# A change to a kernel

A Trainium2 kernel in raw Bass. Each change is traced through the code before it is run; then its result is given, and at the end why.

## The inputs

From the reference program:

~~~python
kernel_name = 'mk_pixart_seq_d2_seqx_r4_36a305'
~~~

The reference program's inputs, by name, type and shape:

~~~text
x: float32 [8, 256, 256]
cond_1024: float32 [8, 256]
ctx_768: float32 [8, 120, 192]
L0_xcond_ln1_w: float32 [256]
L0_xcond_ln1_b: float32 [256]
L0_xcond_g1_w: float32 [256, 256]
L0_xcond_g1_b: float32 [256]
L0_xcond_b1_w: float32 [256, 256]
L0_xcond_b1_b: float32 [256]
L0_xcond_ln2_w: float32 [256]
L0_xcond_ln2_b: float32 [256]
L0_xcond_g2_w: float32 [256, 256]
L0_xcond_g2_b: float32 [256]
L0_xcond_b2_w: float32 [256, 256]
L0_xcond_b2_b: float32 [256]
L0_xcond_sa_wq: float32 [256, 1024]
L0_xcond_sa_wkv: float32 [256, 2048]
L0_xcond_sa_wo: float32 [1024, 256]
L0_xcond_sa_bo: float32 [256]
L0_xcond_ca_lnc_w: float32 [192]
L0_xcond_ca_lnc_b: float32 [192]
L0_xcond_ca_wq: float32 [256, 1024]
L0_xcond_ca_wkv: float32 [192, 2048]
L0_xcond_ca_wo: float32 [1024, 256]
L0_xcond_ca_bo: float32 [256]
L0_xcond_ff_w1: float32 [256, 1024]
L0_xcond_ff_b1: float32 [1024]
L0_xcond_ff_w2: float32 [1024, 256]
L0_xcond_ff_b2: float32 [256]
L1_xcond_W_ada: float32 [256, 1536]
L1_xcond_b_ada: float32 [1536]
L1_xcond_W_qkv: float32 [256, 768]
L1_xcond_b_qkv: float32 [768]
L1_xcond_W_proj: float32 [256, 256]
L1_xcond_b_proj: float32 [256]
L1_xcond_W_ctx: float32 [192, 256]
L1_xcond_b_ctx: float32 [256]
L1_xcond_W_q: float32 [256, 256]
L1_xcond_W_k: float32 [256, 256]
L1_xcond_W_v: float32 [256, 256]
L1_xcond_W_out: float32 [256, 256]
L1_xcond_b_out: float32 [256]
L1_xcond_W_fc1: float32 [256, 1024]
L1_xcond_b_fc1: float32 [1024]
L1_xcond_W_fc2: float32 [1024, 256]
L1_xcond_b_fc2: float32 [256]
~~~

## The kernel

This version passes the check below. Parts that the changes do not touch are left out, as marked.

~~~python
from contextlib import ExitStack
import numpy as np
import concourse.bass as bass
from concourse import mybir
F32 = mybir.dt.float32
F16 = mybir.dt.float16
ALU = mybir.AluOpType
ACT = mybir.ActivationFunctionType
AX_X = mybir.AxisListType.X
P = 128
NB, N, D = 8, 256, 256
KD = D // P
TT = N // P
H = 16
NC, DC = 120, 192
TURNS = NB // 2
HI, LO = 0, 1
PARTS = ((HI, HI), (HI, LO), (LO, HI))
W_SCALE = 64.0
P_SCALE = 1024.0
CHUNK = 1024
COLS = {}
def _columns():
    at = 0
    for name, c in (("ln1_w", 2), ("ln1_b", 2), ("ln2_w", 2), ("ln2_b", 2), ("g1_b", 2), ("b1_b", 2),
                    ("g2_b", 2), ("b2_b", 2), ("lnc_w", 2), ("lnc_b", 2), ("ff_b1", 8), ("b_ada", 12),
                    ("b_qk", 4), ("b_ctx", 2), ("b_fc1", 8)):
        COLS[name] = at
        at += c
    return at
NCOLS = _columns()
class Stage:
    def __init__(self, nc, ctx, index, name, kind, coef, eps, DH=0, cross=False, rope=False, gelu=None, order=0):
        self.index, self.name, self.kind, self.coef, self.eps = index, name, kind, coef, eps
        self.cross, self.rope, self.gelu, self.order = cross, rope, gelu, order
        self.att = kind == "att"
        def sem(what):
            return ctx.enter_context(nc.semaphore(f"{name}_{what}"))
        if self.att:
# ... lines 40 to 51 left out
            self.ahead = 2 if cross else 6
            self.NQK = self.M
            self.NV = (2 * self.KT) if DH == 64 else 1
            self.s_ready = sem("s_ready")
            self.max_ready = sem("max_ready")
# ... lines 57 to 65 left out
            self.v_hi = sem("v_hi")
            self.v_ready = sem("v_ready")
            self.vbias = DH == 16 and not cross
            if self.vbias:
                self.v_raw = sem("v_raw")
            self.qk_raw = sem("qk_raw")
            self.qk_out = sem("qk_out")
            if rope:
                self.rope_step = sem("rope_step")
            if cross:
                self.ctx_in = [sem(f"ctx_in{k}") for k in (0, 1)]
                self.chat_ready = sem("chat_ready")
                self.c_f32 = sem("c_f32")
                self.c_hi = sem("c_hi")
                self.cT_ready = sem("cT_ready")
                if rope:
                    self.ctx_stats = sem("ctx_stats")
                    self.ctx_sums = sem("ctx_sums")
# ... lines 84 to 91 left out
    def norms(self):
        return [("next", w, 0) for w in ["LN"] + ["CN"] * self.cross + ["LX"] + ["CX"] * self.cross]
    def inputs(self):
        return [("next", w, j) for w, j in [("LNT", 0)] + [("CT", 0)] * self.cross
                + [("CP", 0)] * (self.cross and not self.rope)
                + ([("QK", j) for j in range(self.NQK)] if self.att else [])]
    def values(self):
        return [("next", "V", j) for j in range(self.NV)] if self.att else []
    def at_time(self, n):
        return [(what, n - lag) for what, lag in (("S", 0), ("T", 2), ("E", 0), ("AV", 4)) if 0 <= n - lag < self.U]
    def head(self):
        return [("next",) + s for n in range(self.ahead) for s in self.at_time(n)] if self.att else []
    def first_steps(self):
        return ([("next", "W", (self, c)) for c in range(self.chunks)] + self.norms() + self.inputs()
                + self.values() + self.head())
    def steps(self, nxt, heavy=None):
        split = [("own", "W", (heavy, c)) for c in range(heavy.chunks)] if heavy else []
        side = nxt.inputs() if nxt else []
        norms = nxt.norms() if nxt else []
        values = nxt.values() if nxt else []
        half = len(norms) // 2
        out = []
        if not self.att:
            out = norms[:half] + [("own", "F1", j) for j in range(2)] + norms[half:]
            out += [("own", "F1", j) for j in range(2, 4)] + side + values + (nxt.head() if nxt else [])
            return out + [("own", "WO", 0)] + split
        follows = nxt.ahead if nxt and nxt.att else 0
        first_side = self.ahead + 2
        slots = max(1, min(len(side), self.U - 1 - first_side))
        first_value = first_side + slots
        value_slots = self.U + 3 - first_value
        end = self.U + max(4, follows)
        due = []
        for n in range(end):
            both = [("own",) + s for s in self.at_time(n)]
            if 0 <= n - self.U < follows:
                both += [("next",) + s for s in nxt.at_time(n - self.U)]
            main = [s for what in ("S", "T", "E") for s in both if s[1] == what]
            products = [s for s in both if s[1] == "AV"]
            if n >= self.ahead:
                out += main
                if n == self.ahead:
                    out += norms[:half]
                if n == self.ahead + 1:
                    out += norms[half:]
                if split:
                    out.append(split.pop(0))
                if first_side <= n < first_side + slots:
                    k = n - first_side
                    out += side[k * len(side) // slots:(k + 1) * len(side) // slots]
                if first_value <= n < first_value + value_slots:
                    k = n - first_value
                    out += values[k * len(values) // value_slots:(k + 1) * len(values) // value_slots]
                while due and due[0][0] <= n:
                    out.append(("own", "OT", due.pop(0)[1]))
                out += products
            if 4 <= n < self.U + 4 and (n - 4) % self.UI == self.UI - 1:
                due.append((n + 2, (n - 4) // self.UI))
        out += [("own", "OT", n) for _, n in due]
        return out + [("own", "WO", 0)] + split
JOBS = ("LNT", "CT", "CP", "QK", "V", "OT", "F1", "WO")
def count_jobs(steps):
    return sum(s[1] in JOBS for s in steps)
def build(nc, x_dram, ctx_dram, condT, cols, ropes, rows, weights, out):
    with ExitStack() as ctx:
        def sb(name, shape, dtype=F32):
            return ctx.enter_context(nc.sbuf_tensor(name, shape, dtype))
        def sem(name):
            return ctx.enter_context(nc.semaphore(name))
        stages = [
            Stage(nc, ctx, 0, "sa0", "att", 0, 1e-5, DH=64, rope=True, order=0),
            Stage(nc, ctx, 1, "ca0", "att", 0, 1e-5, DH=64, cross=True, rope=True, order=1),
            Stage(nc, ctx, 2, "ff0", "ffn", 1, 1e-5, gelu=ACT.Gelu),
            Stage(nc, ctx, 3, "sa1", "att", 2, 1e-6, DH=16, order=2),
            Stage(nc, ctx, 4, "ca1", "att", 3, 1e-6, DH=16, cross=True, order=3),
            Stage(nc, ctx, 5, "ff1", "ffn", 4, 1e-6, gelu=ACT.Gelu_apprx_tanh),
        ]
        xs = [x_dram] + [nc.dram_tensor(f"x_after_{st.name}", [NB, N, D], F32, kind="Internal").ap()
                       for st in stages[:-1]] + [out]
        coef_dram = nc.dram_tensor("coefs", [5, NB, P, 4], F32, kind="Internal").ap()
        WSIZE = 8192
# ... lines 173 to 175 left out
        for st in stages:
            pieces = {}
            for src, k, n, at in weights[st.index].values():
                for kt in range(k):
                    col_, rows_ = at + kt * n, min(P, src.shape[0] - kt * P)
                    pieces.setdefault(col_ // CHUNK, []).append(
                        (col_ % CHUNK, rows_, n, src[kt * P:kt * P + rows_, :]))
            chunks.append([pieces[c] for c in sorted(pieces)])
            st.chunks = len(pieces)
        colsb = sb("colsb", [P, NCOLS])
        condsb = sb("condsb", [P, KD, NB])
# ... lines 187 to 232 left out
        def bank(name):
            return ctx.enter_context(nc.psum_tensor(name, [P, 512], F32))
# ... lines 235 to 266 left out
        def wview(st, name):
            k, n, at = weights[st.index][name][1:4]
            return wsplit[st.index % 2][:, :, at:at + k * n].rearrange("p s (k n) -> p s k n", k=k)
        def vview(t):
            st = t.st
            return vaug[t.par][:, :, 0:st.KT * H * (st.DH + 1)].rearrange("p s (t h d) -> p s t h d", t=st.KT, h=H)
        def kview(t):
            flat = kbd[t.par][:, :, :].rearrange("p h n -> p (h n)")
            return flat[:, 0:H * t.st.NK].rearrange("p (h n) -> p h n", h=H)
        class Batch:
            def __init__(self, st, i, par):
                self.st, self.i, self.par = st, i, par
                self.B = 2 * i + par
                self.G = 2 * i + (par + NB * st.index)
                self.GP = i + TURNS * st.index
        class Jobs:
            def __init__(self, i, per_turn, at):
                self.i, self.per_turn, self.at = i, per_turn, at
            def slot(self):
                j, self.at = self.at, self.at + 1
                return j % 2, self.i * (self.per_turn // 2) + j // 2, self.i * self.per_turn + j + 1
        def chunks_before(st, c):
            return sum(len(x) for x in chunks[:st.index]) + c
        def loads_before(st, c):
            g = chunks_before(st, c)
            flat = [x for stage_chunks in chunks for x in stage_chunks]
            return sum(len(x) for x in flat[g % 2:g:2])
# ... lines 294 to 316 left out
        def _(sp):
# ... lines 318 to 339 left out
            def store_y(t, b):
                sp.wait_ge(y_ready, t.G + 1)
                sp.dma_start(xs[t.st.index + 1][b].rearrange("(t p) d -> p t d", p=P), yt[t.par][:, :, :])\
                    .then_inc(stored[t.par], 16)
# ... lines 344 to 350 left out
            for s, st in enumerate(stages):
# ... lines 352 to 356 left out
                for par in (0, 1):
                    if nxt:
                        load_x(Batch(nxt, 0, par), par)
                    store_y(Batch(st, TURNS - 1, par), NB - 2 + par)
            for par in (0, 1):
                sp.wait_ge(stored[par], 16 * TURNS * len(stages) + 1)
        @block.gpsimd
        def _(pool):
# ... lines 365 to 382 left out
            def blank(st, par):
                t = Batch(st, 0, par)
                g.memset(kbd[par][:, :, :], 0.0)
                for kt in range(st.KT):
                    g.memset(vview(t)[:, HI, kt, :, st.DH], 1.0)
                    last = g.memset(vview(t)[:, LO, kt, :, st.DH], 0.0)
                last.then_inc(kv_blank, 1)
                pool.wait_ge(kv_blank, 2 * st.order + par + 1)
            def enter(st):
                if st.att:
                    if st.index:
                        pool.wait_ge(y_ready, NB * st.index - 1)
                    else:
                        pool.wait_ge(mod_mm, 1)
                    blank(st, 0)
                    if st.index == 0:
                        blank(st, 1)
            def norm_rstd(t):
                pool.wait_ge(ln_sums, t.G + 1)
                g.tensor_tensor(veps[:, :], mv[:, :, 1], epsb[:, t.st.index // 3, :], ALU.add)\
                    .then_inc(ln_veps, 1)
                pool.wait_ge(ln_veps, t.G + 1)
                g.tensor_tensor(rstd[:, :], veps[:, :], halfpow[:, :], ALU.pow).then_inc(ln_rstd, 1)
                pool.wait_ge(x_in[t.par], 32 * (t.GP + 1))
                g.tensor_tensor(xb[t.par][:, :, :], xt[t.par][:, :, :],
                                rowsb[:, t.st.index, :].unsqueeze(1).to_broadcast([P, TT, D]), ALU.add)\
                    .then_inc(xb_ready, 1)
            def ctx_norm_rstd(t):
                st = t.st
                pool.wait_ge(st.ctx_sums, t.B + 1)
                g.tensor_tensor(cveps[0:NC, :], cmv[0:NC, 1:2], epsb[0:NC, 0, 0:1], ALU.add)\
                    .then_inc(st.ctx_veps, 1)
                pool.wait_ge(st.ctx_veps, t.B + 1)
                g.tensor_tensor(crstd[0:NC, :], cveps[0:NC, :], halfpow[0:NC, 0:1], ALU.pow)\
                    .then_inc(st.ctx_rstd, 1)
            def finish_qk(t, j):
                st, B = t.st, t.B
                kv = kview(t)
                if st.rope:
                    half = st.NQK // 2
                    isk = j >= half
                    cols_ = st.NK if isk else N
                    m = 2 * (j % half)
                    view = lambda buf: buf[:, 0:2 * cols_].rearrange("p (m n) -> p m n", m=2)
                    pool.wait_ge(st.qk_raw, B * st.NQK + j + 1)
                    sin = ropesb[:, 3 if isk else 1, 0:cols_].unsqueeze(1).to_broadcast([P, 2, cols_])
                    g.tensor_tensor(view(sh[j % 2]), view(sh[j % 2]), sin, ALU.mult).then_inc(st.rope_step, 1)
                    pool.wait_ge(st.rope_step, B * st.NQK + j + 1)
                    if not isk:
                        g.tensor_tensor(qT[t.par][:, m:m + 2, :], view(t1[j % 2]), view(sh[j % 2]), ALU.add)\
                            .then_inc(st.qk_out, 1)
                    else:
                        for hh in (0, 1):
                            r = slice(64 * hh, 64 * hh + 64)
                            dst = kv[r, 2 * m + hh:2 * m + 4:2, :]
                            last = g.tensor_tensor(dst, view(t1[j % 2])[r], view(sh[j % 2])[r], ALU.add)
                        last.then_inc(st.qk_out, 1)
                        pool.wait_ge(st.qk_out, B * st.NQK + j + 1)
                elif j == 1:
                    pool.wait_ge(st.qk_raw, B * 2 + 2)
                    for m in (0, 1):
                        last = g.tensor_tensor(
                            kv[:, 8 * m:8 * m + 8, :],
                            ksb[:, m, 0:st.NK].unsqueeze(1).to_broadcast([P, 8, st.NK]),
                            headmask[:, :].unsqueeze(2).to_broadcast([P, 8, st.NK]), ALU.mult)
                    last.then_inc(st.qk_out, 1)
            def run(own, nxt, jobs, steps):
                for whose, what, j in steps:
                    if what == "LN":
                        norm_rstd(nxt)
                    elif what == "CN" and nxt.st.rope:
                        ctx_norm_rstd(nxt)
                    elif what == "QK":
                        finish_qk(nxt, j)
                    elif what == "F1":
                        pool.wait_ge(own.st.g_f32, own.B * 4 + j + 1)
# ... lines 459 to 461 left out
            def begin(st):
                if st.att and st.index:
                    pool.wait_ge(y_ready, NB * st.index)
                    blank(st, 1)
            walk(pool, run, enter, begin)
        @block.scalar
        def _(act):
            a = nc.scalar
            def load_chunk(st, c):
                for col_, rows_, n, src in chunks[st.index][c]:
                    act.dma_start(wload[chunks_before(st, c) % 2][0:rows_, col_:col_ + n], src)\
                        .then_inc(w_in[chunks_before(st, c) % 2], 16)
            def begin(st):
                if st.index + 1 < len(stages):
                    nxt = stages[st.index + 1]
                    act.wait_ge(w_ready, chunks_before(nxt, 0))
                    for c in range(2):
                        load_chunk(nxt, c)
            act.wait_ge(blank0, 1)
            for c in range(2):
# ... lines 482 to 487 left out
            def col(name, c, rows_=P):
                return colsb[0:rows_, COLS[name] + c:COLS[name] + c + 1]
            def run(own, nxt, jobs, steps):
                    for whose, what, j in steps:
                        t = own if whose == "own" else nxt
                        st, B = t.st, t.B
                        follows = whose == "next" and own is not None and own.st.att
# ... lines 495 to 498 left out
                        if what == "W":
                            ws, c = j
                            at = chunks_before(ws, c)
                            if 1 <= c < ws.chunks - 1:
                                act.wait_ge(w_ready, at)
                                load_chunk(ws, c + 1)
                            act.wait_ge(w_in[at % 2], 16 * (loads_before(ws, c) + len(chunks[ws.index][c])))
                            a.activation(wsplit[ws.index % 2][:, HI, c * CHUNK:(c + 1) * CHUNK],
                                         wload[at % 2][:, :], ACT.Copy, scale=W_SCALE).then_inc(w_hi, 1)
# ... lines 508 to 517 left out
                        elif what in ("CT", "CP"):
                            act.wait_ge(pj_ready, count)
                            per = 1 if st.rope else 2
                            nth = B * per + (what == "CP") + 1
                            rows_ = P if what == "CP" else DC - P
                            for m, r in ((0, P), (1, rows_)):
                                src = ps[0:r, m * NC:(m + 1) * NC]
                                if what == "CP":
                                    last = a.activation(c32[0:r, m, :], src, ACT.Identity, scale=1 / W_SCALE,
                                                        bias=col("b_ctx", m))
                                elif st.rope:
                                    last = a.activation(c32[0:r, m, :], src, ACT.Identity,
                                                        scale=col("lnc_w", m, r), bias=col("lnc_b", m, r))
# ... lines 531 to 534 left out
                            act.sem_inc(pj_free[k], 1)
                            dst = cT if what == "CP" or st.rope else cRaw
                            a.activation(dst[:, HI, 0, :], c32[:, 0, :], ACT.Copy)
                            a.activation(dst[0:rows_, HI, 1, :], c32[0:rows_, 1, :], ACT.Copy).then_inc(st.c_hi, 1)
                        elif what == "QK" and not st.rope:
                            act.wait_ge(pj_ready, count)
                            for m in (0, 1):
                                if j == 0:
                                    last = a.activation(qT[t.par][:, m, :], pv[:, m, :], ACT.Identity, scale=0.25 / W_SCALE,
                                                        bias=0.0 if st.cross else bq4[:, m:m + 1])
                                else:
                                    if m == 0 and not (isinstance(B, int) and B == 0):
                                        act.wait_ge(st.qk_out, B)
                                    last = a.activation(ksb[:, m, 0:st.NK], ps[:, m * st.NK:(m + 1) * st.NK],
                                                        ACT.Identity, scale=1 / W_SCALE,
                                                        bias=0.0 if st.cross else col("b_qk", 2 + m))
                            last.then_inc(st.qk_raw, 1)
                            act.wait_ge(st.qk_raw, B * 2 + j + 1)
                            act.sem_inc(pj_free[k], 1)
                        elif what == "V":
                            if st.vbias:
                                act.wait_ge(st.v_raw, B + 1)
                                for tt in range(TT):
                                    last = a.activation(vview(t)[:, HI, tt, :, 0:16],
                                                        v32[:, tt, :].rearrange("p (h d) -> p h d", h=H), ACT.Copy)
                            else:
                                act.wait_ge(pj_ready, count)
                                tt, h0, nh = (j // 2, 8 * (j % 2), 8) if st.DH == 64 else (0, 0, H)
                                last = a.activation(vview(t)[0:st.KP, HI, tt, h0:h0 + nh, 0:st.DH],
                                                    ps[0:st.KP, 0:nh * st.DH].rearrange("p (h d) -> p h d", h=nh),
                                                    ACT.Copy, scale=1 / W_SCALE)
                            last.then_inc(st.v_hi, 1)
                        elif what == "E":
                            act.wait_ge(st.max_ready, B * st.U + j + 1)
                            if j >= 2:
                                act.wait_ge(st.pt_ready, B * st.U + j - 1)
                            elif follows:
                                act.wait_ge(own.st.pt_ready, (own.B + 1) * own.st.U + j - 1)
                            for hh in range(st.HU):
                                c = slice(hh * st.NK, (hh + 1) * st.NK)
                                last = a.activation(prob[j % 2][:, c], ps_s[j % 2][:, c], ACT.Exp,
                                                    bias=negmax[j % 2][:, hh:hh + 1])
                            last.then_inc(st.p_ready, 1)
# ... lines 578 to 585 left out
                        elif what == "OT":
                            act.wait_ge(pj_ready, count)
                            g_, tt = j // TT, j % TT
                            a.activation(oT[:, HI, 2 * g_:2 * g_ + 2, tt * P:tt * P + P],
                                         ps[:, 0:256].rearrange("p (f n) -> p f n", f=2), ACT.Copy)\
# ... lines 591 to 604 left out
        def _(dve):
# ... lines 606 to 635 left out
            def norm(t):
                xs_ = xt[t.par]
                dve.wait_ge(x_in[t.par], 32 * (t.GP + 1))
                for tt in range(TT):
                    last = v.bn_stats(stats[:, tt, :], xs_[:, tt, :])
                last.then_inc(ln_stats, 1)
                dve.wait_ge(ln_stats, t.G + 1)
                v.memset(tick[:, :], 0.0)
                for tt in range(TT):
                    last = v.bn_aggr(mv[:, tt, :], stats[:, tt, :])
                last.then_inc(ln_sums, 1)
            def normalise(t):
                xs_ = xt[t.par]
                dve.wait_ge(ln_rstd, t.G + 1)
                if not (isinstance(t.G, int) and t.G == 0):
                    dve.wait_ge(h_ready, t.G)
                for tt in range(TT):
                    last = v.tensor_scalar(xhat[:, tt, :], xs_[:, tt, :], mv[:, tt, 0:1],
                                           rstd[:, tt:tt + 1], ALU.subtract, ALU.mult)
                last.then_inc(xhat_ready, 1)
            def norm_ctx(t):
                st = t.st
                rows_ = ctxt[t.par][0:NC, :]
                dve.wait_ge(st.ctx_in[t.par], 16 * (t.i + 1))
                if st.rope:
                    v.bn_stats(cstats[0:NC, :], rows_).then_inc(st.ctx_stats, 1)
                    dve.wait_ge(st.ctx_stats, t.B + 1)
                    v.memset(tick[:, :], 0.0)
                    v.bn_aggr(cmv[0:NC, :], cstats[0:NC, :]).then_inc(st.ctx_sums, 1)
            def normalise_ctx(t):
                st = t.st
                rows_ = ctxt[t.par][0:NC, :]
                if st.rope:
                    dve.wait_ge(st.ctx_rstd, t.B + 1)
                    v.tensor_scalar(chat[0:NC, :], rows_, cmv[0:NC, 0:1], crstd[0:NC, 0:1],
                                    ALU.subtract, ALU.mult).then_inc(st.chat_ready, 1)
                else:
                    v.tensor_copy(chat[0:NC, :], rows_).then_inc(st.chat_ready, 1)
            def run(own, nxt, jobs, steps):
                    for whose, what, j in steps:
                        t = own if whose == "own" else nxt
                        st, B = t.st, t.B
                        follows = whose == "next" and own is not None and own.st.att
                        if what in JOBS:
                            k, before, count = jobs.slot()
# ... lines 681 to 692 left out
                        elif what in ("CT", "CP"):
                            per = 1 if st.rope else 2
                            dve.wait_ge(st.c_hi, B * per + (what == "CP") + 1)
                            dst, done = (cT, st.cT_ready) if what == "CP" or st.rope else (cRaw, st.c_raw)
                            rows_ = P if what == "CP" else DC - P
                            v.tensor_tensor(dst[:, LO, 0, :], c32[:, 0, :], dst[:, HI, 0, :], ALU.subtract)
                            v.tensor_tensor(dst[0:rows_, LO, 1, :], c32[0:rows_, 1, :], dst[0:rows_, HI, 1, :],
                                            ALU.subtract).then_inc(done, 1)
                        elif what == "OT":
                            dve.wait_ge(st.oT_hi, B * st.NO + j + 1)
                            g_, tt = j // TT, j % TT
                            dst = oT[:, :, 2 * g_:2 * g_ + 2, tt * P:tt * P + P]
                            v.tensor_tensor(dst[:, LO], ps[:, 0:256].rearrange("p (f n) -> p f n", f=2),
                                            dst[:, HI], ALU.subtract).then_inc(st.oT_done, 1)
                            dve.wait_ge(st.oT_done, B * st.NO + j + 1)
                            dve.sem_inc(pj_free[k], 1)
                        elif what == "F1":
                            dve.wait_ge(st.g_hi, B * 4 + j + 1)
                            dst = oT[:, :, 2 * j:2 * j + 2, :]
                            v.tensor_tensor(dst[:, LO], t1[j % 2][:, :].rearrange("p (m n) -> p m n", m=2),
                                            dst[:, HI], ALU.subtract).then_inc(st.g_ready, 1)
                        elif what == "LN":
                            norm(t)
                        elif what == "CN":
                            norm_ctx(t)
                        elif what == "LX":
                            normalise(t)
                        elif what == "CX":
                            normalise_ctx(t)
                        elif what == "QK" and st.rope:
                            half = st.NQK // 2
                            isk = j >= half
                            n = st.NK if isk else N
                            dve.wait_ge(pj_ready, count)
                            if j >= 2:
                                dve.wait_ge(st.qk_out, B * st.NQK + j - 1)
                            cos = ropesb[:, 2 if isk else 0, 0:n].unsqueeze(1).to_broadcast([P, 2, n])
                            v.tensor_tensor(t1[j % 2][:, 0:2 * n].rearrange("p (m n) -> p m n", m=2),
                                            ps[:, 0:2 * n].rearrange("p (m n) -> p m n", m=2), cos, ALU.mult)
                            v.stream_shuffle(sh[j % 2][:, 0:2 * n], ps[:, 0:2 * n], [c ^ 1 for c in range(32)])\
                                .then_inc(st.qk_raw, 1)
                            dve.wait_ge(st.qk_raw, B * st.NQK + j + 1)
                            dve.sem_inc(pj_free[k], 1)
                        elif what == "V":
                            if st.vbias:
                                dve.wait_ge(pj_ready, count)
                                for tt in range(TT):
                                    last = v.scalar_tensor_tensor(v32[:, tt, :], ps[:, tt * D:(tt + 1) * D],
                                                                  1 / W_SCALE, rowsb[:, 6, :], ALU.mult, ALU.add)
                                last.then_inc(st.v_raw, 1)
                                dve.wait_ge(st.v_hi, B + 1)
                                for tt in range(TT):
                                    dst = vview(t)[:, :, tt, :, 0:16]
                                    last = v.tensor_tensor(dst[:, LO], v32[:, tt, :].rearrange("p (h d) -> p h d", h=H),
                                                           dst[:, HI], ALU.subtract)
                            else:
                                dve.wait_ge(st.v_hi, B * st.NV + j + 1)
                                tt, h0, nh = (j // 2, 8 * (j % 2), 8) if st.DH == 64 else (0, 0, H)
                                dst = vview(t)[0:st.KP, :, tt, h0:h0 + nh, 0:st.DH]
                                last = v.scalar_tensor_tensor(
                                    dst[:, LO], ps[0:st.KP, 0:nh * st.DH].rearrange("p (h d) -> p h d", h=nh),
                                    1 / W_SCALE, dst[:, HI], ALU.mult, ALU.subtract)
                            last.then_inc(st.v_ready, 1)
                            dve.wait_ge(st.v_ready, B * st.NV + j + 1)
                            dve.sem_inc(pj_free[k], 1)
                        elif what == "S":
                            dve.wait_ge(st.s_ready, B * st.U + j + 1)
                            if j >= 2:
                                dve.wait_ge(st.p_ready, B * st.U + j - 1)
                            elif follows:
                                dve.wait_ge(own.st.p_ready, (own.B + 1) * own.st.U + j - 1)
                            v.tensor_reduce(negmax[j % 2][:, 0:st.HU],
                                            ps_s[j % 2][:, 0:st.HU * st.NK].rearrange("p (h n) -> p h n", h=st.HU),
                                            AX_X, ALU.max, negate=True).then_inc(st.max_ready, 1)
                        elif what == "T":
                            dve.wait_ge(st.pt_hi, B * st.U + j + 1)
                            dst = probT[j % 4][0:st.KP]
                            v.scalar_tensor_tensor(dst[:, LO], ps_t[j % 2][0:st.KP, :], P_SCALE, dst[:, HI],
                                                   ALU.mult, ALU.subtract).then_inc(st.pt_copied, 1)
                        elif what == "AV" and j % st.UI == st.UI - 1:
                            n = j // st.UI
                            dve.wait_ge(st.av_done, B * st.U + j + 1)
                            w = st.DH + 1
                            o = ps_o[n % 2][:, 0:st.HG * w].rearrange("p (h d) -> p h d", h=st.HG)
                            v.reciprocal(rinv[n % 2][:, 0:st.HG], o[:, :, st.DH]).then_inc(st.rinv_ready, 1)
                            dve.wait_ge(st.rinv_ready, B * st.NO + n + 1)
                            if n >= 2:
                                dve.wait_ge(st.oT_done, B * st.NO + n - 1)
                            v.tensor_tensor(osb[n % 2][:, :].rearrange("p (h d) -> p h d", h=st.HG),
                                            o[:, :, 0:st.DH],
                                            rinv[n % 2][:, 0:st.HG].unsqueeze(2).to_broadcast([P, st.HG, st.DH]),
                                            ALU.mult).then_inc(st.o_ready, 1)
                        elif what == "WO":
                            dve.wait_ge(pj_ready, count)
                            dve.wait_ge(xb_ready, t.G + 1)
                            if True:
                                dve.wait_ge(stored[t.par], 16 * t.GP + 1)
                            v.scalar_tensor_tensor(yt[t.par][:, :, :], ps[:, :].rearrange("p (t d) -> p t d", t=TT),
                                                   1 / W_SCALE, xb[t.par][:, :, :], ALU.mult, ALU.add)\
                                .then_inc(y_ready, 1)
# ... lines 793 to 796 left out
        def _(pe):
            te = nc.tensor
            pe.wait_ge(param_in, 64)
            pe.wait_ge(mod_w_in, 16 * len(weights["mod"]))
            pe.wait_ge(mod_step, 3)
            tile = 0
# ... lines 803 to 815 left out
            def enter(st):
                if st.index:
                    pe.wait_ge(w_ready, chunks_before(st, st.chunks))
            def project(ps_out, lhsT, rhs, rows_):
                todo = [(k, r, a_, b_) for k, r in enumerate(rows_) for a_, b_ in PARTS]
                for n, (k, r, a_, b_) in enumerate(todo):
                    last = te.matmul(ps_out, lhsT(a_, k, r), rhs(b_, k, r), start=(n == 0),
                                     stop=(n == len(todo) - 1))
                return last
            def run(own, nxt, jobs, steps):
                    for whose, what, j in steps:
                        t = own if whose == "own" else nxt
                        st, B = t.st, t.B
                        follows = whose == "next" and own is not None and own.st.att
                        if what in JOBS:
                            k_, before, _count = jobs.slot()
                            ps = ps_j[k_]
                            pv = ps[:, :].rearrange("p (m n) -> p m n", m=2)
                            pe.wait_ge(pj_free[k_], before + 1)
                        if what == "LNT" and st.index == 0 and own is None:
                            pe.wait_ge(w_ready, chunks_before(st, st.chunks))
                        if what == "LNT":
                            pe.wait_ge(xhat_ready, t.G + 1)
                            for f in range(KD):
                                for tt in range(TT):
                                    last = te.transpose(pv[:, f, tt * P:(tt + 1) * P],
                                                        xhat[:, tt, f * P:(f + 1) * P], ident[:, :])
                        elif what == "CT":
                            pe.wait_ge(st.chat_ready, B + 1)
                            te.transpose(ps[:, 0:NC], chat[0:NC, 0:P], ident[0:NC, 0:NC])
                            last = te.transpose(ps[0:64, NC:2 * NC], chat[0:NC, P:DC], ident[0:NC, 0:NC])
                        elif what == "CP":
                            pe.wait_ge(st.c_raw, B + 1)
                            w = wview(st, "wctx")
                            for m in (0, 1):
                                last = project(ps[:, m * NC:(m + 1) * NC],
                                               lambda s, k, r: w[0:r, s, k, m * P:(m + 1) * P],
                                               lambda s, k, r: cRaw[0:r, s, k, :], (P, DC - P))
                        elif what == "QK":
                            half = st.NQK // 2
                            isk = j >= half
                            if j == 0:
                                pe.wait_ge(h_ready, t.G + 1)
                            if j == half and st.cross:
                                pe.wait_ge(st.cT_ready, B + 1)
                            w = wview(st, "wk" if isk else "wq")
                            n = st.NK if isk else N
                            src = cT if isk and st.cross else hT
                            rows_ = (P, DC - P) if isk and st.cross and st.rope else (P, P)
                            for mm in (0, 1):
                                m = 2 * (j % half) + mm
                                last = project(ps[:, mm * n:(mm + 1) * n],
                                               lambda s, k, r: w[0:r, s, k, m * P:(m + 1) * P],
                                               lambda s, k, r: src[0:r, s, k, 0:n], rows_)
                        elif what == "V":
                            w = wview(st, "wv")
                            src = cT if st.cross else hT
                            rows_ = (P, DC - P) if st.cross and st.rope else (P, P)
                            if st.DH == 64:
                                tt, hf = j // 2, j % 2
                                last = project(ps[0:st.KP, :],
                                               lambda s, k, r: src[0:r, s, k, tt * P:tt * P + st.KP],
                                               lambda s, k, r: w[0:r, s, k, hf * 512:(hf + 1) * 512], rows_)
                            else:
                                for tt in range(st.KT):
                                    last = project(ps[0:st.KP, tt * 256:(tt + 1) * 256],
                                                   lambda s, k, r: src[0:r, s, k, tt * P:tt * P + st.KP],
                                                   lambda s, k, r: w[0:r, s, k, :], rows_)
                        elif what == "S":
                            if j == 0:
                                if st.rope:
                                    pe.wait_ge(st.qk_out, (B + 1) * st.NQK)
                                else:
                                    pe.wait_ge(st.qk_raw, (B + 1) * 2)
                                    pe.wait_ge(st.qk_out, B + 1)
                            if j >= 2:
                                pe.wait_ge(st.p_ready, B * st.U + j - 1)
                            elif follows:
                                pe.wait_ge(own.st.p_ready, (own.B + 1) * own.st.U + j - 1)
                            grp, rest = j // (TT * st.UI), j % (TT * st.UI)
                            tt, h0 = rest // st.UI, grp * st.HG + (rest % st.UI) * st.HU
                            kv = kview(t)
                            step = min(st.HU, st.TH)
                            for h in range(h0, h0 + st.HU, step):
                                c = (h - h0) * st.NK
                                last = te.matmul(ps_s[j % 2][:, c:c + step * st.NK],
                                                 qT[t.par][:, h // st.TH, tt * P:(tt + 1) * P],
                                                 kv[:, h:h + step, :], start=True, stop=True)
                            last.then_inc(st.s_ready, 1)
                        elif what == "T":
                            pe.wait_ge(st.p_ready, B * st.U + j + 1)
                            if j >= 2:
                                pe.wait_ge(st.pt_copied, B * st.U + j - 1)
                            elif follows:
                                pe.wait_ge(own.st.pt_copied, (own.B + 1) * own.st.U + j - 1)
                            for blk in range(4):
                                last = te.transpose(ps_t[j % 2][0:st.KP, blk * P:(blk + 1) * P],
                                                    prob[j % 2][:, blk * st.KP:(blk + 1) * st.KP], ident[:, :])
                            last.then_inc(st.pt_ready, 1)
                        elif what == "AV":
                            if j == 0:
                                pe.wait_ge(st.v_ready, (B + 1) * st.NV)
                                pe.wait_ge(kv_blank, 2 * st.order + t.par + 1)
                            pe.wait_ge(st.pt_copied, B * st.U + j + 1)
                            n = j // st.UI
                            if j % st.UI == 0:
                                if n >= 2:
                                    pe.wait_ge(st.o_ready, B * st.NO + n - 1)
                                elif follows:
                                    pe.wait_ge(own.st.o_ready, (own.B + 1) * own.st.NO + n - 1)
                            grp, rest = j // (TT * st.UI), j % (TT * st.UI)
                            w = st.DH + 1
                            for hh in range(st.HU):
                                pos = (rest % st.UI) * st.HU + hh
                                for kt in range(st.KT):
                                    blk = hh * st.KT + kt
                                    for n_part, (pp, vp) in enumerate(PARTS):
                                        last = te.matmul(ps_o[n % 2][:, pos * w:(pos + 1) * w],
                                                         probT[j % 4][0:st.KP, pp, blk * P:(blk + 1) * P],
                                                         vview(t)[0:st.KP, vp, kt, grp * st.HG + pos, :],
                                                         start=(kt == 0 and n_part == 0),
                                                         stop=(kt == st.KT - 1 and n_part == 2))
                            last.then_inc(st.av_done, 1)
                        elif what == "OT":
# ... lines 940 to 943 left out
                        elif what == "F1":
                            if j == 0:
                                pe.wait_ge(h_ready, t.G + 1)
                            w = wview(st, "w1")
                            for mm in (0, 1):
                                m = 2 * j + mm
                                last = project(pv[:, mm, :], lambda s, k, r: w[:, s, k, m * P:(m + 1) * P],
                                               lambda s, k, r: hT[:, s, k, :], (P, P))
                        elif what == "WO":
                            w = wview(st, "wo")
                            if st.att:
                                pe.wait_ge(st.oT_done, (B + 1) * st.NO)
                                kt_n = st.M
                            else:
                                pe.wait_ge(st.g_ready, (B + 1) * 4)
                                kt_n = 8
                            for tt in range(TT):
                                last = project(pv[:, tt, :], lambda s, k, r: oT[:, s, k, tt * P:(tt + 1) * P],
                                               lambda s, k, r: w[:, s, k, :], (P,) * kt_n)
# ... lines 963 to 965 left out
def kernel(**inputs):
# ... lines 967 to 971 left out
    def dram(name, a):
        a = np.ascontiguousarray(a)
        arrays[name] = a
        return nc.dram_tensor(name, a.shape, _mybir.dt.from_np(a.dtype), kind="ExternalInput").ap()
    L0, L1 = "L0_xcond_", "L1_xcond_"
    g = {k: np.asarray(v) for k, v in inputs.items()}
    def columns(v):
        v = np.concatenate([v, np.zeros((-len(v)) % P, v.dtype)])
        return v.reshape(-1, P).T
    qkv_b = g[L1 + "b_qkv"]
# ... lines 982 to 996 left out
    def w(name):
        return dram("in_" + name, g[name])
    def place(*items):
        out, at = {}, 0
        for name, src, n in items:
            k = -(-src.shape[0] // P)
            out[name] = (src, k, n, at)
            at += k * n
        return out
# ... lines 1006 to 1026 left out
    out = nc.dram_tensor("out_0", [NB, N, D], _mybir.dt.float32, kind="ExternalOutput").ap()
# ... lines 1028 to 1031 left out
~~~

## The check

Each version is built for the chip and then run in the instruction-level simulator with its race detector on. The run must end, and the outputs must be finite and agree with the reference within bounds. A version can fail by a data race, a semaphore race, a deadlock, NaN or inf, wrong values, a read of memory that it has not written, or a refusal by the build. The simulator fills memory that was never written with NaN and refuses most reads of bytes that still belong to an earlier tile.

## Change 1, to the kernel above

~~~diff
--- before.py
+++ after.py
@@ -117,9 +117,9 @@
             return out + [("own", "WO", 0)] + split
         follows = nxt.ahead if nxt and nxt.att else 0
         first_side = self.ahead + 2
-        slots = max(1, min(len(side), self.U - 1 - first_side))
+        slots = max(1, min(len(side), self.U + 1 - first_side))
         first_value = first_side + slots
-        value_slots = self.U + 3 - first_value
+        value_slots = max(self.U + 3, first_value + 1) - first_value
         end = self.U + max(4, follows)
         due = []
         for n in range(end):
@@ -419,10 +419,9 @@
                 st, B = t.st, t.B
                 kv = kview(t)
                 if st.rope:
-                    half = st.NQK // 2
-                    isk = j >= half
+                    isk = j % 2
                     cols_ = st.NK if isk else N
-                    m = 2 * (j % half)
+                    m = 2 * (j // 2)
                     view = lambda buf: buf[:, 0:2 * cols_].rearrange("p (m n) -> p m n", m=2)
                     pool.wait_ge(st.qk_raw, B * st.NQK + j + 1)
                     sin = ropesb[:, 3 if isk else 1, 0:cols_].unsqueeze(1).to_broadcast([P, 2, cols_])
@@ -559,7 +558,7 @@
                                                         v32[:, tt, :].rearrange("p (h d) -> p h d", h=H), ACT.Copy)
                             else:
                                 act.wait_ge(pj_ready, count)
-                                tt, h0, nh = (j // 2, 8 * (j % 2), 8) if st.DH == 64 else (0, 0, H)
+                                tt, h0, nh = (j % st.KT, 8 * (j // st.KT), 8) if st.DH == 64 else (0, 0, H)
                                 last = a.activation(vview(t)[0:st.KP, HI, tt, h0:h0 + nh, 0:st.DH],
                                                     ps[0:st.KP, 0:nh * st.DH].rearrange("p (h d) -> p h d", h=nh),
                                                     ACT.Copy, scale=1 / W_SCALE)
@@ -720,11 +719,10 @@
                         elif what == "CX":
                             normalise_ctx(t)
                         elif what == "QK" and st.rope:
-                            half = st.NQK // 2
-                            isk = j >= half
+                            isk = j % 2
                             n = st.NK if isk else N
                             dve.wait_ge(pj_ready, count)
-                            if j >= 2:
+                            if j >= 2 or not (isinstance(B, int) and B == 0):
                                 dve.wait_ge(st.qk_out, B * st.NQK + j - 1)
                             cos = ropesb[:, 2 if isk else 0, 0:n].unsqueeze(1).to_broadcast([P, 2, n])
                             v.tensor_tensor(t1[j % 2][:, 0:2 * n].rearrange("p (m n) -> p m n", m=2),
@@ -747,7 +745,7 @@
                                                            dst[:, HI], ALU.subtract)
                             else:
                                 dve.wait_ge(st.v_hi, B * st.NV + j + 1)
-                                tt, h0, nh = (j // 2, 8 * (j % 2), 8) if st.DH == 64 else (0, 0, H)
+                                tt, h0, nh = (j % st.KT, 8 * (j // st.KT), 8) if st.DH == 64 else (0, 0, H)
                                 dst = vview(t)[0:st.KP, :, tt, h0:h0 + nh, 0:st.DH]
                                 last = v.scalar_tensor_tensor(
                                     dst[:, LO], ps[0:st.KP, 0:nh * st.DH].rearrange("p (h d) -> p h d", h=nh),
@@ -852,18 +850,17 @@
                                                lambda s, k, r: w[0:r, s, k, m * P:(m + 1) * P],
                                                lambda s, k, r: cRaw[0:r, s, k, :], (P, DC - P))
                         elif what == "QK":
-                            half = st.NQK // 2
-                            isk = j >= half
+                            isk = j % 2
                             if j == 0:
                                 pe.wait_ge(h_ready, t.G + 1)
-                            if j == half and st.cross:
+                            if j == 1 and st.cross:
                                 pe.wait_ge(st.cT_ready, B + 1)
                             w = wview(st, "wk" if isk else "wq")
                             n = st.NK if isk else N
                             src = cT if isk and st.cross else hT
                             rows_ = (P, DC - P) if isk and st.cross and st.rope else (P, P)
                             for mm in (0, 1):
-                                m = 2 * (j % half) + mm
+                                m = 2 * (j // 2) + mm
                                 last = project(ps[:, mm * n:(mm + 1) * n],
                                                lambda s, k, r: w[0:r, s, k, m * P:(m + 1) * P],
                                                lambda s, k, r: src[0:r, s, k, 0:n], rows_)
@@ -872,7 +869,7 @@
                             src = cT if st.cross else hT
                             rows_ = (P, DC - P) if st.cross and st.rope else (P, P)
                             if st.DH == 64:
-                                tt, hf = j // 2, j % 2
+                                tt, hf = j % st.KT, j // st.KT
                                 last = project(ps[0:st.KP, :],
                                                lambda s, k, r: src[0:r, s, k, tt * P:tt * P + st.KP],
                                                lambda s, k, r: w[0:r, s, k, hf * 512:(hf + 1) * 512], rows_)
@@ -882,9 +879,9 @@
                                                    lambda s, k, r: src[0:r, s, k, tt * P:tt * P + st.KP],
                                                    lambda s, k, r: w[0:r, s, k, :], rows_)
                         elif what == "S":
-                            if j == 0:
+                            if j % (TT * st.UI) == 0:
                                 if st.rope:
-                                    pe.wait_ge(st.qk_out, (B + 1) * st.NQK)
+                                    pe.wait_ge(st.qk_out, B * st.NQK + 2 * (j // (TT * st.UI)) + 2)
                                 else:
                                     pe.wait_ge(st.qk_raw, (B + 1) * 2)
                                     pe.wait_ge(st.qk_out, B + 1)
@@ -913,8 +910,10 @@
                                                     prob[j % 2][:, blk * st.KP:(blk + 1) * st.KP], ident[:, :])
                             last.then_inc(st.pt_ready, 1)
                         elif what == "AV":
+                            if j % (st.U // 2) == 0:
+                                halves = 2 if st.NV == 1 else 1 + 2 * j // st.U
+                                pe.wait_ge(st.v_ready, B * st.NV + halves * st.NV // 2)
                             if j == 0:
-                                pe.wait_ge(st.v_ready, (B + 1) * st.NV)
                                 pe.wait_ge(kv_blank, 2 * st.order + t.par + 1)
                             pe.wait_ge(st.pt_copied, B * st.U + j + 1)
                             n = j // st.UI
~~~

### Trace

1. The hunks in order.
- `steps`: `slots` is capped at `self.U + 1 - first_side` instead of `self.U - 1 - first_side`. `value_slots` gets a floor of 1.
- Pool `finish_qk`: in rope stages, `isk = j % 2`, `m = 2 * (j // 2)`. Touches `qT`, `kbd`, `t1`, `sh`, `qk_out`.
- ScalarE V: `tt = j % KT`, head half `j // KT`. Touches `vaug`.
- VectorE QK: same `isk`, and the `qk_out` wait now also runs for j = 0, 1 when B is not the integer 0.
- VectorE V: same index change as ScalarE.
- PE QK: `isk = j % 2`, the `cT_ready` wait at j = 1, `m = 2 * (j // 2) + mm`.
- PE V: `tt, hf = j % KT, j // KT`.
- PE S: waits at every head group; rope waits for `B * NQK + 2 * grp + 2`.
- PE AV: `v_ready` waited in two halves.

2. Constants, since lines 40 to 51 are left out. T transposes 4 blocks and AV uses `blk = hh * st.KT + kt`, so HU*KT = 4. Self stages have NK = 256, KT = 2, HU = 2; cross stages have NK = 120, KT = 1, HU = 4. Units cover 16 heads by TT = 2, so U = 16 (self) and 8 (cross). OT handles 256 columns, so HG = 4 at DH = 64 (UI = 2 for sa0, 1 for ca0) and HG = 16 at DH = 16 (UI = 8 for sa1, 4 for ca1). NQK = M is 8 at DH = 64. At DH = 16 it is 2, which agrees with `pe.wait_ge(st.qk_raw, (B + 1) * 2)`.

3. Do the interleaved QK indices agree on every engine? sa0, j = 0: q, m = 0, 1. j = 1: k, m = 0, 1. j = 7: k, m = 6, 7. Pool writes `kv[r, 2 * m + hh:2 * m + 4:2, :]` with m = 6, which is heads 12 to 15. PE, VectorE and Pool share the formula. At DH = 16, j = 1 gives `isk = 1`, m = 0, 1, as before. The mapping is consistent.

4. Does S see its q and k in rope stages? sa0: group = j // 4, heads 4*grp to 4*grp+3, tiles 2*grp and 2*grp+1. The wait is `B * 8 + 2 * grp + 2`: 2 at j = 0, 4 at j = 4, 8 at j = 12. Pool increments `qk_out` once per j in queue order, and the k case waits for its own increment. ca0: group = j // 2, the same tiles. Closed by `2 * (j // (TT * st.UI)) + 2`.

5. Can VectorE overwrite `t1`/`sh` while Pool still reads them? Inside a stage, j = 0 waits for `B * 8 - 1` (old j = 6 finished) and j = 1 for `B * 8` (old j = 7). At ca0's first batch B is the integer 0, so no wait exists, and the own S waits cover less than they used to. Is anything else ordering it? Pool's `finish_qk(own, 7)` ends with `pool.wait_ge(st.qk_out, B * st.NQK + j + 1)`, and only then runs `norm_rstd(nxt)`. VectorE's LX has `dve.wait_ge(ln_rstd, t.G + 1)` at n = 7, and ca0's QK 0 is not reached until n = 10. That `ln_rstd` wait closes the question.

6. V and AV. sa0: V0, V1 are hf = 0, tt = 0, 1; V2, V3 are hf = 1. AV at j = 0 waits for `B * 4 + 2`, and j < 8 uses heads 0 to 7. At j = 8, `halves = 2` gives +4. ca0: NV = 2, waits +1 at j = 0 and +2 at j = 4, where heads 8 and up begin. NV = 1: `2 * 1 // 2 = 1`. The halves match the writers.

7. The new schedule, stage by stage. sa0 to sa0: side = LNT + 8 QK = 9, `first_side = 8`, slots = min(9, 9) = 9, so LNT is at n = 8 and QK7 at n = 16. At n = 16 the list first gets `main`, which holds next S0. It needs QK0 and QK1, emitted at n = 9 and 10. S4 at n = 20 needs QK2, QK3. V comes at n = 17, 18, and next AV0 at n = 20. No inversion here.

8. sa0 to ca0: side = 10, slots = 9; QK0, QK1 are at n = 10, 11, ahead of S0 at n = 16. ca0 to ca0: `first_side = 4`, slots = min(10, 8 + 1 - 4) = 5, two items per n. QK0, QK1 are at n = 5 and QK6, QK7 at n = 8, after next S0 in the list. S0 needs only +2, so it passes. The next S2 needs +4, already emitted. V sits at n = 9, 10.

9. ca0 to sa1: side = LNT, QK0, QK1, slots = 3, n = 4, 5, 6; S0 at n = 8 is later. sa1 to sa1: slots = 3 at n = 8 to 10, unchanged. sa1 to ca1: side = LNT, CT, CP, QK0, QK1 = 5, n = 8 to 12, S0 at n = 16. All ordered.

10. ca1 to ca1. `ahead = 2`, U = 8, `first_side = 4`. Side is LNT, CT, CP, QK0, QK1 (5 items, because `self.cross and not self.rope` adds CP). The old cap was 8 - 1 - 4 = 3, putting QK1 at n = 6. The new cap is 8 + 1 - 4 = 5, so one item each: LNT n = 4, CT n = 5, CP n = 6, QK0 n = 7, QK1 n = 8. Is QK1 still ahead of next S0? At n = 8, `0 <= n - self.U < follows` holds with follows = 2, so `both` contains next S0. `out += main` is executed before `out += side[...]`. The order is therefore S0(next), own T6, E0(next), then QK1(next).

11. Does S0 in a non-rope stage tolerate that? The else branch is unchanged:
`pe.wait_ge(st.qk_raw, (B + 1) * 2)` and `pe.wait_ge(st.qk_out, B + 1)`. For next batch B = 1 this demands `qk_raw >= 4`. Batch 0 gave 2 and QK0 of batch 1 gives the third. The fourth comes from ScalarE's QK j = 1, after `act.wait_ge(pj_ready, count)`, which needs PE's QK1 projection. PE issues that projection after the S0 wait, in its own stream. PE stands at S0 and never reaches QK1.

12. Could another engine supply the missing count? Only the ScalarE QK branch increments `qk_raw` when `st.rope` is false, once per j. ScalarE has E0(next) before QK1 as well, waiting on `max_ready`, which needs VectorE's S0 and so `s_ready` from PE. Pool's `finish_qk` at j = 1 waits for `B * 2 + 2`. All of them depend on the same PE queue. `walk` and `run`'s left-out lines are unseen, but the printed PE branch issues steps in list order. A cycle is certain on every schedule.

13. Does anything fail before stage ca1? The `value_slots` floor never binds for the attention stages traced: 19 against 18 for sa0, 11 against 10 for ca0 and ca1. `kbd` and `vaug` alternate by parity, and PE finishes the older batch's S and AV before the jobs that lead to the new writes. Job order still alternates the two PSUM slots with unchanged counts. Operand shapes and dtypes are unchanged, so no new legality question arises.

14. Weighing. The rope regrouping and half-V waits hold up; the least obvious access, `t1` reuse at ca0's first batch, is ordered through `ln_rstd`. The stretched `slots` cap moves ca1's QK1 behind next S0, whose non-rope wait still requires both projections. The forecast is a deadlock in ca1 with PE stuck on `qk_raw`, and no earlier fault was found.

Verdict before the run: it deadlocks (chance of passing: 4 in 100).

### Result

The version deadlocked.

~~~text
DeadlockException: Deadlock detected!
simulate(): machine quiescent with 7 timeline(s) still parked — deadlock:
  Core 0: PE waits for ACT, ACT waits for PE.
  The program has branches, so an instruction said to be still to come may never run.
  Core 0: PE is stuck at I-15000 (EventSemaphore, just before kernel.py:898): ca1_qk_raw (Sem174) is 3 and must be >= 4. ACT I-4020 (Activation, kernel.py:542) adds 1 on each pass of its loop, and ACT is stuck in that loop at I-4024; 5 more instructions would add to it.
  Core 0: ACT is stuck at I-4024 (EventSemaphore, just before kernel.py:583): ca1_pt_ready (Sem164) is 6 and must be >= 7. PE I-14843 (Matmult, kernel.py:909) adds 1 on each pass of its loop, and PE is stuck in that loop at I-15000; 31 more instructions would add to it.
  Core 0: SP is stuck at I-16404 (FusedRegOps, just before kernel.py:342): y_ready (Sem213) is 32 and must be >= 33. DVE I-7785 (TensorScalarPtr, kernel.py:788) would add 1, but comes 20 instructions after I-7740, where DVE is stuck; 7 more instructions would add to it.
  Core 0: DVE is stuck at I-7740 (RegisterAlu, just before kernel.py:762): ca1_s_ready (Sem161) is 8 and must be >= 9. PE I-14838 (Matmult, kernel.py:898) adds 1 on each pass of its loop, and PE is stuck in that loop at I-15000; 29 more instructions would add to it.
  Core 0: PL is stuck at I-1414 (TensorTensor, kernel.py:443): ca1_qk_raw (Sem174) is 3 and must be >= 4. ACT I-4020 (Activation, kernel.py:542) adds 1 on each pass of its loop, and ACT is stuck in that loop at I-4024; 5 more instructions would add to it.
~~~

## Trying a fix

Steps 10 to 12 found this fault. PE at line 898 is next S0, needing `ca1_qk_raw` 4 of 3; ACT's missing `ca1_pt_ready` 7 is own T6, queued behind S0. `slots` needs its old cap where the next stage is not rope.

~~~diff
--- before.py
+++ after.py
@@ -118,5 +118,5 @@
         follows = nxt.ahead if nxt and nxt.att else 0
         first_side = self.ahead + 2
-        slots = max(1, min(len(side), self.U + 1 - first_side))
+        slots = max(1, min(len(side), self.U + (1 if nxt and nxt.rope else -1) - first_side))
         first_value = first_side + slots
         value_slots = max(self.U + 3, first_value + 1) - first_value
~~~

For ca1 the cap returns to 3, so QK1 is listed at n = 6 and next S0 at n = 8. Other non-rope successors keep their slot counts, since the cap does not bind there. Rope successors keep the stretched cap with their per-group waits. In ca1 the split `v_ready` wait reduces to the old count. The remaining risk is a second fault in ca1 or ff1, or a race that the deadlock hid. Chance of passing: 93 in 100.

The patched version passed the check.

The run confirms that the patched version passes the simulator's check; it was not run on a chip. The patch cures the fault: ca1's QK1 is listed at n = 6, before next S0 at n = 8. It gives up the wider spread only for ca1 feeding itself. A non-rope cap of `self.U - first_side` would list QK0 and QK1 at n = 7, which no run tested. No hunk was tested alone.

## Why change 1 failed

A blocking queue has to list every producer that it feeds before the wait that counts it. The rule comes from PE's in-order `run` list and the non-rope wait for `(B + 1) * 2`. Before the change, `self.U - 1 - first_side` gave ca1 three slots, so QK1 stood at n = 6.

A chip would hang too (not run): the code makes the wait unsatisfiable, and the Trainium skill's page on debugging hangs lists unsatisfiable semaphore waits as a cause.

The trace in hindsight. The forecast was right, and for the reported cause. Steps 10 and 11 decided it and hold. Step 9 is false in one item: no transition from ca0 to sa1 exists, because `stages` puts ff0 between them. From ca0 the side list is only ff0's LNT, so `slots` is 1, and sa1 is entered through ff0's own branch of `steps`, which does not use `slots`. The forecast does not rest on that item.

Step 12 places ScalarE's E0 before QK1. That holds, but the message shows ScalarE stopped one item sooner. The stopping line, 583, is left out, so ScalarE's T branch for own T6 is the likely reading. Step 2 inferred its constants from visible uses, because the assignments are left out; the printed counts fit U = 8 and two projections per batch. The doubts closed in steps 5 and 6 concern hunks that the patched version retains.

To carry over. When a change stretches a slot range in a software-pipelined step list, place each producer and its first consumer from the next batch for every stage kind. Then compare each consumer's wait count with the producers listed before it, especially where one kind waits per group and another for all.
